# A change to a kernel

A Trainium2 kernel in raw Bass. Each change is traced through the code before it is run; then its result is given, and at the end why.

## The inputs

From the reference program:

~~~python
kernel_name = 'mk_vit_tower_postln_d2_tok_img1024_r4_d6d796'
~~~

The reference program's inputs, by name, type and shape:

~~~text
x: float32 [16, 96, 96, 3]
L0_tok_W_proj: float32 [256, 768]
L0_tok_b_proj: float32 [256]
L0_tok_pos_emb: float32 [36, 256]
L0_attn_Wq: float32 [256, 256]
L0_attn_Wk: float32 [64, 256]
L0_attn_Wv: float32 [64, 256]
L0_attn_W1: float32 [1024, 256]
L0_attn_W2: float32 [256, 1024]
L0_ffn_fast_b: float32 [16, 16]
L0_ffn_w_fc: float32 [1024, 256]
L0_ffn_w_proj: float32 [256, 1024]
L0_ffn_u: float32 [1024, 16]
L0_ffn_v: float32 [16, 256]
L0_ffn_gate: float32 []
L1_attn_Wqkv: float32 [256, 768]
L1_attn_Wout: float32 [256, 256]
L1_ffn_ln_w: float32 [256]
L1_ffn_ln_b: float32 [256]
L1_ffn_router_w: float32 [256, 8]
L1_ffn_gate_w: float32 [8, 256, 512]
L1_ffn_up_w: float32 [8, 256, 512]
L1_ffn_down_w: float32 [8, 512, 256]
L1_ffn_sh_gate: float32 [256, 512]
L1_ffn_sh_up: float32 [256, 512]
L1_ffn_sh_down: float32 [512, 256]
~~~

## The kernel

This version passes the check below. Parts that the changes do not touch are left out, as marked.

~~~python
from contextlib import ExitStack
import numpy as np
import concourse.bass as bass
from concourse import mybir
ALU = mybir.AluOpType
ACT = mybir.ActivationFunctionType
F32 = mybir.dt.float32
F32R = mybir.dt.float32r
BF16 = mybir.dt.bfloat16
I32 = mybir.dt.int32
AX = mybir.AxisListType
P = 128
IMAGES = 16
SEQ = 36
TOK = IMAGES * SEQ
HALF = TOK // 2
PAD = 608
D = 256
DC = D // P
PATCH = 768
PC = PATCH // P
HID = 1024
HC = HID // P
HD = 16
KVW = 4 * HD
RANK = 16
TILE = 96
NT = TOK // TILE
TH = NT // 2
EXPERTS = 8
INNER = 512
IC = INNER // P
# ... lines 33 to 35 left out
SLOTS = EXPERTS
STEPS = TOK // PART - 1
assert SLOTS * PART >= TOK - PART
SETS = 4
EPS = 1e-5
# ... lines 41 to 44 left out
CONST = {}
# ... lines 46 to 51 left out
def program(nc, patches, w_patch, patch_bias, pos, qkv0, w1, w2, w_fc, w_proj, u, v, fast_b, gate, qkv1, w_out,
            ln_w, ln_b, ln_w_row, ln_b_row, router, experts, shared, consts, out):
    ctx = ExitStack()
    with ctx:
        def sb(name, shape, dt=F32):
            return ctx.enter_context(nc.sbuf_tensor(name, shape, dt))
        def sem(name):
            return ctx.enter_context(nc.semaphore(name))
# ... lines 60 to 74 left out
        pat_sb = under(6, 0, PC, TOK)
# ... lines 76 to 80 left out
        w1_sb = nc.alloc_sbuf_tensor_at("w1_sb", [P, DC, HID], F32, offset=next_place())
# ... lines 82 to 90 left out
        wo_sb = sb("wo_sb", [P, DC, D])
# ... lines 92 to 100 left out
        osb = late[:, 1536:2560].rearrange("p (n r d) -> p n r d", n=2, r=2)
# ... lines 102 to 105 left out
        oT = sb("oT", [P, DC, TOK])
# ... lines 107 to 132 left out
        ident, ones = const("ident"), const("ones")
# ... lines 134 to 136 left out
        smax, srec = sm(32), sm(32)
# ... lines 138 to 140 left out
        mhalf, rstd2 = sm(NT), sm(TH)
# ... lines 142 to 146 left out
        yrow = late[:, NT * D:NT * D + SLOTS * D].rearrange("p (a b) -> p a b", a=SLOTS)
        empty = late[:, NT * D + NT * ROW:NT * D + NT * ROW + ROW]
        sflat = soft[:, :, :, :].rearrange("p a b c -> p (a b c)")
        slot_x = sflat[:, 0:SLOTS * ROW].rearrange("p (a b) -> p a b", a=SLOTS)
        xsT = sflat[:, SLOTS * ROW:SLOTS * ROW + 2 * DC * SLOT].rearrange("p (n c t) -> p n c t", n=2, c=DC)
        shmid = big[:, 0:IC * TOK].rearrange("p (a b) -> p a b", a=IC)
        _b = IC * TOK
        mids = big[:, _b:_b + 2 * INNER].rearrange("p (n a) -> p n a", n=2)
        hmT = oT[:, :, :].rearrange("p a b -> p (a b)")[:, 0:2 * INNER].rearrange("p (n c t) -> p n c t", n=2, c=IC)
        lg, gt8, ohot, tmp8 = sm(48), sm(48), sm(48), sm(48)
        half, q4, ratio, here1, here2, ids8 = sm(TH), sm(TH), sm(NT), sm(NT), sm(NT), sm(SLOTS)
# ... lines 158 to 160 left out
        eslot = sm(SLOTS)
        ystats, ymv, yrstd = sm(6), sm(2 * SLOTS), sm(SLOTS)
        posi = sb("posi", [P, NT], I32)
        eint = sb("eint", [P, SLOTS], I32)
        wk = sb("wk", [P, SLOTS * EXPERTS])
        yidx = sb("yidx", [P, SLOTS], I32)
        bidx = sb("bidx", [P, SLOTS], I32)
        ps = ctx.enter_context(nc.psum_tensor("ps", [P, 8, 512], F32))
# ... lines 169 to 175 stand in the diff
        dve_step = sem("dve_step")
        embedded = sem("embedded")
        h_ready = sem("h_ready")
        pads_zero = sem("pads_zero")
        qk_done = sem("qk_done")
        w_grouped = sem("w_grouped")
# ... lines 182 to 188 left out
        k_ready = sem("k_ready")
        k_ready2 = sem("k_ready2")
        s_done = sem("s_done")
        s_sub = sem("s_sub")
        s_exp = sem("s_exp")
        ring_full = sem("ring_full")
# ... lines 195 to 200 stand in the diff
        hi_ready = sem("hi_ready")
        sq_ready = sem("sq_ready")
        x_hi_ready = sem("x_hi_ready")
        x_lo_ready = sem("x_lo_ready")
        t_hi_ready = sem("t_hi_ready")
# ... lines 206 to 209 left out
        mid_ready = sem("mid_ready")
        down_done = sem("down_done")
# ... lines 212 to 241 left out
        slot_ld = [sem(f"slot_ld{s}") for s in range(SLOTS)]
        xs_done, xs_out = sem("xs_done"), sem("xs_out")
        gu_done, th_done, mids_ready = sem("gu_done"), sem("th_done"), sem("mids_ready")
        gated = sem("gated")
        hmT_done, hmT_out = sem("hmT_done"), sem("hmT_out")
        y_done, y_sum = sem("y_done"), sem("y_sum")
        y_var, y_rstd, y_fin = sem("y_var"), sem("y_rstd"), sem("y_fin")
        y_st = [sem(f"y_st{i}") for i in range(2)]
        base_out = sem("base_out")
        base_ld = [sem(f"base_ld{s}") for s in range(SLOTS)]
# ... lines 252 to 261 left out
        def model(n, H):
            return 4 + 2 * H if n < 2 else 6 * H
        def normed(n, H):
            return 4 + 2 * H if n < 2 else 2 + 2 * H
        def shared_bank(t):
            return (2, 4, 6, 3, 5, 7)[t]
        def up_bank(i, g):
            return (4 if i == 1 else 6 if i % 2 else 0) + g
        def third(H, m):
# ... lines 271 to 276 stand in the diff
            return 3 if n < 2 else 4
        def raw_at(n):
            return 3 * n if n < 2 else 6 + 4 * (n - 2)
        def raw_bank(n, i):
            return (5 + i) if n == 1 else i
# ... lines 282 to 285 left out
        ring = {}
        for _layer in range(2):
            _steps = [("v", _layer, _s) for _s in range(SETS if _layer else 1)]
            for _s in range(SETS):
                _n = SETS * _layer + _s
# ... lines 291 to 293 left out
            _steps.append(("o", SETS * _layer + SETS - 1))
            for _step in _steps:
                ring[_step] = len(ring)
        def ring_bank(*step):
            return 4 + ring[step] % 2
        def values_at(n):
            return ring[("v", n // SETS, n % SETS if n >= SETS else n // 2)] + 1
        def h_at(stage, H):
            return 4 * stage + 2 * H + 2
        @block.sync
        def _(sp):
            def half_images(H, j):
# ... lines 306 to 314 stand in the diff
            for j in range(3):
                half_images(1, j)
            sp.dma_start(cst[:], consts).then_inc(L["consts"], 16)
            for dst, src in ((u_sb[:], u), (v_sb[:], v), (fb_sb[:], fast_b),
                             (gate_sb[:], gate), (lnw[:], ln_w), (lnb[:], ln_b), (router_sb[:], router)):
                sp.dma_start(dst, src).then_inc(L["small"], 16)
            sp.dma_start(fc_nat, w_fc).then_inc(L["fc"], 16)
            sp.dma_start(w1_sb[:], w1).then_inc(L["w1"], 16)
            sp.wait_ge(o_done, SETS)
            sp.dma_start(w2_sb[:], w2).then_inc(L["w2"], 16)
            sp.dma_start(proj_nat, w_proj).then_inc(L["proj"], 16)
            sp.dma_start(qkv1_sb[:], qkv1).then_inc(L["qkv1"], 16)
            sp.dma_start(wo_sb[:], w_out).then_inc(L["wo"], 16)
            for e in (0, 1, None, 2, 6, 7, 3, 4, 5):
                if e is None:
                    sp.wait_ge(tern_done, 4)
                    sp.dma_start(sh[:], shared).then_inc(L["shared"], 16)
                    continue
                if e == 2:
                    sp.wait_ge(down_done, 8)
                if e == 3:
                    sp.wait_ge(o_done, 2 * SETS)
                sp.dma_start(ex[:, e * EW:(e + 1) * EW], experts[e]).then_inc(in_ex[e], 16)
            sp.wait_ge(zero_ready, 2)
            for s in range(SLOTS):
                sp.dma_start(slot_in[s * SLOT:(s + 1) * SLOT, :], empty).then_inc(slots_zero, 16)
            sp.wait_ge(scattered, 16 * NT)
            for s in range(SLOTS):
                sp.dma_start(slot_x[:, s, :], slot_in[s * SLOT:(s + 1) * SLOT, :]).then_inc(slot_ld[s], 16)
            for H in range(2):
                sp.wait_ge(base_ready, TH * H + TH)
                sp.dma_start(base_rows[H * HALF:(H + 1) * HALF, :].rearrange("(t p) d -> p t d", p=TILE),
                             tm[0:TILE, TH * H:TH * H + TH, :]).then_inc(base_out, 16)
            sp.wait_ge(y_st[0], 16 * (SLOTS // 2))
            sp.wait_ge(y_st[1], 16 * (SLOTS // 2))
        @block.gpsimd
        def _(pool):
# ... lines 352 to 355 left out
            nc.gpsimd.memset(mhalf, -0.5).then_inc(consts_set, 1)
# ... lines 357 to 364 left out
            pool.wait_ge(L["consts"], 16)
            nc.gpsimd.tensor_copy(mask_bf[:, 0:P], ident).then_inc(mask_ready, 1)
# ... lines 367 to 373 left out
            pool.wait_ge(o_done, SETS)
            nc.gpsimd.memset(fb4[:, :, :], 0.0).then_inc(fb_zero, 1)
            pool.wait_ge(fb_zero, 1)
            pool.wait_ge(L["small"], 16 * 7)
            nc.gpsimd.tensor_copy(fb4[:, :, 0:RANK],
                                  fb_sb[:, :].unsqueeze(1).to_broadcast([RANK, 4, RANK])).then_inc(fb_ready, 1)
# ... lines 380 to 382 left out
            for i in range(2 * HC):
                pool.wait_ge(relu_ready, i + 1)
                if i >= 4:
                    pool.wait_ge(mid_ready, 2 * HC + i - 3)
                nc.gpsimd.tensor_tensor(squares[:, i % 4, :], relus[:, i % 4, :], relus[:, i % 4, :],
                                        ALU.mult).then_inc(sq_ready, 1)
            rsqrt(2)
            pool.wait_ge(up_done, 4 * HC)
            pool.wait_ge(mid_ready, 4 * HC)
            nc.gpsimd.memset(vflat[:, 0:512], 0.0).then_inc(v_again, 1)
            pool.wait_ge(v_again, 1)
            for hh in range(2):
                nc.gpsimd.memset(v17[64 * hh:64 * hh + 64, 0, 0:2, hh:16:2, HD:HD + 1], 1.0).then_inc(v_ones, 1)
                pool.wait_ge(v_ones, hh + 3)
            rsqrt(3)
            pool.wait_ge(down_done, 8)
# ... lines 399 to 412 left out
            pool.wait_ge(o_done, 2 * SETS)
# ... lines 414 to 416 left out
            pool.wait_ge(ring_full, ring[("o", 2 * SETS - 1)] + 1)
# ... lines 418 to 422 left out
            pool.wait_ge(slots_zero, 16 * SLOTS)
# ... lines 424 to 431 left out
            pool.wait_ge(scattered, 16 * NT)
            pool.wait_ge(slots_zero, 16 * SLOTS)
            for s in range(SLOTS):
                pool.indirect_dma_start(yrow[:, s, :], None, base_rows,
                                        bass.IndirectOffsetOnAxis(ap=bidx[:, s:s + 1], axis=0)
# ... lines 437 to 443 stand in the diff
                                        yrow[:, s, :], None, bounds_check=TOK - 1,
                                        oob_is_err=False).then_inc(y_st[s % 2], 16)
        @block.scalar
        def _(act):
            def rope_in(layer, H):
                n = 2 * layer + H
                for i in range(chunks_of(n)):
                    act.wait_ge(qk_done, raw_at(n) + i + 1)
                    nc.scalar.activation(raws[H][:, i * HALF:(i + 1) * HALF], ps[:, raw_bank(n, i), 0:HALF], ACT.Copy,
                                         scale=0.25 if i < 2 else 1.0).then_inc(raw_out, 1)
            def v_in_grouped(H):
                if H == 0:
                    act.wait_ge(v_ones, 2)
                act.wait_ge(ring_full, ring[("v", 0, H)] + 1)
                for q in range(2):
                    for hh in range(2):
                        src = ps[64 * q:64 * q + SEQ, ring_bank("v", 0, H), 0:4 * KVW].rearrange("p (a c) -> p a c", c=HD)
                        dst = v17[64 * hh:64 * hh + SEQ, q, 4 * H:4 * H + 4, :, 0:HD].rearrange(
                            "p r (k b e) d -> p (r k) b e d", k=4, b=2)
                        last = nc.scalar.activation(dst[:, :, :, hh, :],
                                                    src.unsqueeze(2).to_broadcast([SEQ, 16, 2, HD]), ACT.Copy)
                last.then_inc(ring_free, 1)
            def v_in(s):
                if s == 0:
                    act.wait_ge(v_ones, 4)
                act.wait_ge(ring_full, ring[("v", 1, s)] + 1)
# ... lines 470 to 475 left out
                last.then_inc(ring_free, 1)
            def softmax_exp(n):
                for h in range(2):
                    act.wait_ge(s_sub, 2 * n + h + 1)
                    x = soft[:, n % 2, 16 * h:16 * h + 16, 0:SEQ]
                    nc.scalar.activation(x, x, ACT.Exp).then_inc(s_exp, 1)
            def weights_in(n):
                for r in range(4):
                    act.wait_ge(ring_full, ring[("p", n, r)] + 1)
# ... lines 485 to 487 left out
                    nc.scalar.activation(pT[:, 4 * r:4 * r + 4, :, :], src, ACT.Copy).then_inc(ring_free, 1)
            def heads_out(n):
                s = n % SETS
                act.wait_ge(ring_full, ring[("o", n)] + 1)
                nc.scalar.activation(oT[:, :, s * 4 * SEQ:(s + 1) * 4 * SEQ].rearrange("p c (b i) -> p c b i", i=SEQ),
                                     bank(ring_bank("o", n)).rearrange("p (c b i) -> p c b i", c=DC, b=4)[:, :, :, 0:SEQ],
                                     ACT.Copy).then_inc(ring_free, 1)
# ... lines 495 to 499 left out
            def first_tanh(i):
                act.wait_ge(up_done, i + 1)
# ... lines 502 to 537 left out
            for k in range(PC):
                act.dma_start(wp_sb[:, k, :], w_patch[:, k, :]).then_inc(L[f"wp{k}"], 16)
            act.dma_start(qkv0_sb, qkv0).then_inc(L["qkv0"], 16)
            act.wait_ge(L["qkv0"], 16)
            for i, at in enumerate((0, 32, D)):
                src = qkv0_sb[:, :, at - at % D:at - at % D + D].rearrange("p k (g h) -> p k g h", g=4)
                nc.scalar.activation(qk0_sb[:, :, i * P:(i + 1) * P].rearrange("p k (g h) -> p k g h", g=4),
                                     src[:, :, :, at % D:at % D + 32], ACT.Copy).then_inc(w_grouped, 1)
# ... lines 546 to 551 left out
            def ternary_out(r):
# ... lines 553 to 557 left out
                nc.scalar.activation(dst, bank(r % 4), ACT.Copy).then_inc(tern_out, 1)
            def x_high(H):
                for m in range(2):
                    act.wait_ge(fm_done, 2 * H + m + 1)
                    nc.scalar.activation(x_hi[:, m, cols(H)], ps[:, 4 + 2 * H + m, 0:HALF],
                                         ACT.Copy).then_inc(x_hi_ready, 1)
            for r in range(2):
                act.wait_ge(u_done, r + 1)
                nc.scalar.activation(uT[:, r * 512:(r + 1) * 512], bank(r), ACT.Copy).then_inc(u_out, 1)
# ... lines 567 to 571 left out
            def low_rank(H):
                act.wait_ge(t_done, 2 * H + 1)
                nc.scalar.activation(t1[:, cols(H)], ps[0:RANK, 4 + 2 * H, 0:HALF], ACT.Copy).then_inc(t1_ready, 1)
            def high_part(H):
                act.wait_ge(t_done, 2 * H + 2)
                nc.scalar.activation(t4[:, cols(H)], ps[:, 5 + 2 * H, 0:HALF], ACT.Copy).then_inc(t_hi_ready, 1)
# ... lines 578 to 580 left out
            for i in range(2 * HC):
                act.wait_ge(up_done, 2 * HC + i + 1)
# ... lines 583 to 595 left out
            def shared_tanh(i):
                act.wait_ge(up_done, 4 * HC + 2 * i + 1)
                nc.scalar.activation(shmid[:, i % IC, cols(i // IC)], ps[:, up_bank(i, 0), 0:HALF], ACT.Tanh,
                                     scale=0.5).then_inc(sh_act, 1)
            def experts_rows(pair):
                act.wait_ge(xe_done, pair + 1)
                for t in (2 * pair, 2 * pair + 1):
                    nc.scalar.activation(xe[0:TILE, t, 0:D], ps[0:TILE, xe_bank(t), (t % 2) * D:(t % 2) * D + D],
                                         ACT.Copy, scale=score[0:TILE, t:t + 1]).then_inc(xe_ready, 1)
# ... lines 605 to 611 left out
            for i in range(2, 2 * IC):
                shared_tanh(i)
            def tokens_out(s):
# ... lines 615 to 617 left out
                nc.scalar.activation(xsT[:, s % 2, :, :], bank(0)[:, 0:2 * SLOT].rearrange("p (c t) -> p c t", c=DC),
                                     ACT.Copy).then_inc(xs_out, 1)
            def gate_tanh(s):
                act.wait_ge(gu_done, s + 1)
                if s >= 2:
                    act.wait_ge(hmT_done, s - 1)
                nc.scalar.activation(mids[:, s % 2, :], bank(1 + 2 * (s % 2)), ACT.Tanh, scale=0.5).then_inc(th_done, 1)
            tokens_out(0)
# ... lines 626 to 636 stand in the diff
                    tokens_out(s + 2)
        @block.vector
        def _(dve):
            chain = [0]
            def link(ins):
                chain[0] += 1
                ins.then_inc(dve_step, 1)
                dve.wait_ge(dve_step, chain[0])
            V = nc.vector
            def embedding(H, m):
                dve.wait_ge(embedded, 2 * H + m + 1)
                V.scalar_tensor_tensor(
                    hT[:, m, cols(H)].rearrange("p (b t) -> p b t", t=SEQ),
                    ps[:, 4 + 2 * H + m, 0:HALF].rearrange("p (b t) -> p b t", t=SEQ), pbias[:, m:m + 1],
                    pos_sb[:, m, :].unsqueeze(1).to_broadcast([P, 8, SEQ]), ALU.add, ALU.add).then_inc(h_ready, 1)
            V.memset(blank[:], 0.0).then_inc(blank_zero, 1)
            dve.wait_ge(L["bias"], 32)
            embedding(0, 0)
            embedding(0, 1)
            def ternary_scale(nat, half, nhalf, scale, name):
                dve.wait_ge(L[name], 16)
                link(V.tensor_reduce(scale, nat, AX.X, ALU.add, apply_absolute_value=True))
                link(V.tensor_scalar(scale, scale, 1.0 / nat.shape[2], 1e-5, ALU.mult, ALU.max))
                V.tensor_scalar(half, scale, 0.5, None, ALU.mult)
                link(V.tensor_scalar(nhalf, scale, -0.5, None, ALU.mult))
            def ternary(nat, half, nhalf, b, scratch_read):
                n = nat.shape[2]
                at = (b % 2) * n if n < HID else 0
                scratch = below[:, at:at + n]
# ... lines 666 to 671 left out
            def rope_swap(n):
# ... lines 673 to 677 left out
                V.stream_shuffle(swp[:, 0:w], raws[n % 2][:, 0:w],
                                 [(i // HD) * HD + (i + HD // 2) % HD for i in range(32)]).then_inc(swapped, 1)
            def rope_sin(n):
                dve.wait_ge(swapped, n + 1)
                dve.wait_ge(L["consts"], 16)
                a = chunks_of(n) * 8
                s4 = swp[:, 0:a * SEQ].rearrange("p (a t) -> p a t", t=SEQ)
                V.tensor_tensor(s4, s4, const("sin").unsqueeze(1).to_broadcast([P, a, SEQ]),
                                ALU.mult).then_inc(sin_done, 1)
            def rope_cos(n):
                a = chunks_of(n) * 8
                r4 = raws[n % 2][:, 0:a * SEQ].rearrange("p (a t) -> p a t", t=SEQ)
                V.tensor_tensor(r4, r4, const("cos").unsqueeze(1).to_broadcast([P, a, SEQ]),
                                ALU.mult).then_inc(cos_done, 1)
            def rope_add(n):
# ... lines 693 to 697 left out
                V.tensor_tensor(k, k, swp[:, 2 * HALF:w], ALU.add).then_inc(k_roped, 1)
                if n == 2:
                    dve.wait_ge(down_done, 8)
                V.tensor_tensor(qT[:, :, cols(n % 2)], raw[:, 0:2 * HALF].rearrange("p (a t) -> p a t", a=2),
                                swp[:, 0:2 * HALF].rearrange("p (a t) -> p a t", a=2), ALU.add).then_inc(roped, 1)
                dve.wait_ge(k_roped, n + 1)
            def rope_k(layer, H):
                c = DC if layer else 1
                V.tensor_scalar(k2[:, 0:c, 0, cols(H)], keys(layer, H), const("odd")[:, 0:1], None,
                                ALU.mult).then_inc(k_ready, 1)
            def scores_max(n):
                dve.wait_ge(s_done, n + 1)
                link(V.tensor_reduce(smax.rearrange("p (g h) -> p g h", g=4),
                                     ps[:, 0:4, 0:8 * SEQ].rearrange("p g (h j) -> p g h j", j=SEQ), AX.X, ALU.max))
                if n >= 2:
                    dve.wait_ge(ring_full, ring[("p", n - 2, 3)] + 1)
                if n == 0:
                    dve.wait_ge(vb_zero, 2)
                for h in range(2):
                    part = slice(16 * h, 16 * h + 16)
                    V.tensor_tensor(soft[:, n % 2, part, 0:SEQ].rearrange("p (g h) j -> p g h j", g=2),
                                    ps[:, 2 * h:2 * h + 2, 0:8 * SEQ].rearrange("p g (h j) -> p g h j", j=SEQ),
                                    smax[:, part].rearrange("p (g h) -> p g h", g=2).unsqueeze(3).to_broadcast(
                                        [P, 2, 8, SEQ]), ALU.subtract).then_inc(s_sub, 1)
            def scores_norm(n):
                o17 = ps[:, 6:8, 0:16 * (HD + 1)].rearrange("p r (h d) -> p r h d", d=HD + 1)
                dve.wait_ge(o_done, n + 1)
# ... lines 725 to 733 stand in the diff
                rope_sin(n)
                if layer == 0:
                    embedding(1, 0)
                rope_cos(n)
                rope_add(n)
# ... lines 739 to 773 left out
            def first_gate(i):
                dve.wait_ge(up_act, i + 1)
                m = mid[:, i % HC, cols(i // HC)]
                V.scalar_tensor_tensor(m, m, 1.0, ps[:, i % 4, 0:HALF], ALU.add, ALU.mult).then_inc(mid_ready, 1)
            def residual(n, H, scale=None):
                for m in range(2):
                    dve.wait_ge(down_done, 4 * n + 2 * H + m + 1)
                    s = 1.0 if scale is None else scale(m)
                    V.scalar_tensor_tensor(xT[:, m, cols(H)], ps[:, model(n, H) + m, 0:HALF], s, hT[:, m, cols(H)],
                                           ALU.mult, ALU.add).then_inc(x_ready, 1)
            def moments(src, n, twice=False):
# ... lines 785 to 793 left out
                V.tensor_scalar(veps[0:TILE, :], mv[0:TILE, 1:2 * TH:2], EPS, None, ALU.add).then_inc(var_ready, 1)
# ... lines 795 to 812 left out
            def moments_twice(H):
# ... lines 814 to 821 left out
                V.scalar_tensor_tensor(q4[0:TILE, :], veps2[0:TILE, :], 4.0, veps[0:TILE, :], ALU.mult,
                                       ALU.mult).then_inc(q4_ready, 1)
            def norm_twice(H):
                dve.wait_ge(o_done, 2 * SETS)
# ... lines 826 to 830 left out
            def feature_major(n, H):
                for m in range(2):
                    dve.wait_ge(fm_done, 4 * n + 2 * H + m + 1)
                    V.tensor_copy(hT[:, m, cols(H)], ps[:, 4 + 2 * H + m, 0:HALF]).then_inc(h_ready, 1)
            def x_low(H):
                for m in range(2):
                    dve.wait_ge(x_hi_ready, 2 * H + m + 1)
                    V.tensor_tensor(x_lo[:, m, cols(H)], ps[:, 4 + 2 * H + m, 0:HALF],
                                    x_hi[:, m, cols(H)].bitcast(F32), ALU.subtract).then_inc(x_lo_ready, 1)
# ... lines 840 to 845 left out
            def square_low(i):
# ... lines 847 to 849 left out
                V.tensor_tensor(r_lo[r], squares[:, i % 4, :], r_hi[r].bitcast(F32),
                                ALU.subtract).then_inc(mid_ready, 1)
            attention(0)
            dve.wait_ge(L["small"], 16 * 7)
# ... lines 854 to 865 left out
            whole = u_sb[:, :, :].unsqueeze(2).to_broadcast(B4)
            u_hi, u_lo = u4[:, :, 0:2, 0:RANK].bitcast(F32R), u4[:, :, 2:4, 0:RANK].bitcast(F32R)
            link(V.tensor_copy(u_hi, whole))
            V.tensor_tensor(u_lo, whole, u4[:, :, 0:2, 0:RANK], ALU.subtract).then_inc(u_ready, 1)
# ... lines 870 to 892 left out
            def shared_gate(i):
# ... lines 894 to 896 left out
                dve.wait_ge(up_done, 4 * HC + 2 * i + 2)
                V.scalar_tensor_tensor(m, m, 0.5, ps[:, up_bank(i, 1), 0:HALF], ALU.mult,
                                       ALU.mult).then_inc(mid_ready, 1)
            def experts_input(H):
                for m in range(2):
                    dve.wait_ge(fm_done, 8 + 2 * H + m + 1)
                    V.tensor_scalar(hT[:, m, cols(H)], ps[:, third(H, m), 0:HALF], lnw[:, m:m + 1],
                                    lnb[:, m:m + 1], ALU.mult, ALU.add).then_inc(h_ready, 1)
# ... lines 905 to 928 left out
            V.tensor_scalar(score[0:TILE, :], score[0:TILE, :], 1.0, 0.5, ALU.add, ALU.mult).then_inc(score_ready, 1)
# ... lines 930 to 954 left out
            link(V.scalar_tensor_tensor(first[0:TILE, :], npart[0:TILE, :], 1.0, first[0:TILE, :], ALU.min, ALU.mult))
            V.tensor_tensor(posi[0:TILE, :], posf[0:TILE, :], first[0:TILE, :], ALU.add).then_inc(pos_ready, 1)
            link(V.tensor_tensor(send, sstart, nslot, ALU.add))
            ws = wk[:, :].rearrange("p (s e) -> p s e", e=EXPERTS)
            link(V.tensor_tensor(ws, const("slot").unsqueeze(2).to_broadcast([P, SLOTS, EXPERTS]),
                                 send.unsqueeze(1).to_broadcast([P, SLOTS, EXPERTS]), ALU.is_ge))
            link(V.tensor_reduce(eslot, ws, AX.X, ALU.add))
            V.tensor_scalar(eint[:, :], eslot, float(EXPERTS - 1), None, ALU.min).then_inc(pos_ready, 1)
            for i in range(2, 2 * IC):
                shared_gate(i)
            def base(t):
                dve.wait_ge(shdown_done, t + 1)
                V.scalar_tensor_tensor(tm[0:TILE, t, :], xn[0:TILE, t, :], ratio[0:TILE, t:t + 1],
                                       ps[0:TILE, shared_bank(t), 0:D], ALU.mult, ALU.add).then_inc(base_ready, 1)
# ... lines 969 to 971 left out
            def slot_rows():
                for s in range(SLOTS):
                    dve.wait_ge(slot_ld[s], 16)
                back = slot_x[:, :, D:ROW].rearrange("p s o -> p (s o)")
                link(V.scalar_tensor_tensor(ids8, back, float(TOK), const("slot"), ALU.is_ge, ALU.mult))
                V.tensor_scalar(bidx[:, :], back, float(TOK - 1), None, ALU.min)
                V.scalar_tensor_tensor(yidx[:, :], ids8, float(SLOT), back, ALU.mult,
                                       ALU.add).then_inc(yidx_ready, 1)
            def slot_norm(s):
                y = yrow[:, s, :]
                dve.wait_ge(base_ld[s], 16)
                dve.wait_ge(y_done, s + 1)
# ... lines 984 to 992 stand in the diff
            slot_rows()
# ... lines 994 to 1002 stand in the diff
        @block.tensor
        def _(pe):
# ... lines 1005 to 1011 stand in the diff
                    last.then_inc(embedded, 1)
            def keep_warm(n, into):
# ... lines 1014 to 1020 stand in the diff
            for k in range(2):
                embed(1, 0, k)
            def second_half():
                for k in range(2, PC):
                    embed(1, 0, k)
                for k in range(PC):
                    embed(1, 1, k)
            def projections(layer, H, w, stage):
# ... lines 1029 to 1034 left out
                for i in range(chunks_of(n)):
                    for k in range(DC):
                        last = mm(ps[:, raw_bank(n, i), 0:HALF], w[:, k, i * P:(i + 1) * P], hT[:, k, cols(H)],
                                  start=(k == 0), stop=(k == DC - 1))
                    last.then_inc(qk_done, 1)
            def grouped_values(w, H):
                into = ring_place("v", 0, H)
                for b in range(8 * H, 8 * H + 8):
                    at = (b // 2 - 4 * H) * KVW
                    for k in range(DC):
                        last = mm(ps[64 * (b % 2):64 * (b % 2) + SEQ, into, at:at + KVW],
# ... lines 1046 to 1048 left out
            def ring_place(*step):
                if ring[step] >= 2:
                    pe.wait_ge(ring_free, ring[step] - 1)
                return ring_bank(*step)
            def set_values(s):
                into = ring_place("v", 1, s)
                for r in range(2):
                    for q in range(2):
                        b = 4 * s + 2 * r + q
                        for k in range(DC):
                            last = mm(ps[64 * q:64 * q + SEQ, into, r * D:(r + 1) * D],
                                      hT[:, k, SEQ * b:SEQ * b + SEQ], qkv1_sb[:, k, 2 * D:3 * D],
                                      start=(k == 0), stop=(k == DC - 1))
# ... lines 1062 to 1070 stand in the diff
                    for c in range(DC):
                        for q in range(2):
                            b = 4 * s + 2 * r + q
                            at = (2 * r + c) * 2 * SEQ
                            for g in range(4):
                                rows = slice(32 * g, 32 * g + 32)
                                last = mm(ps[64 * q:64 * q + SEQ, g, at:at + 2 * SEQ],
                                          qT[rows, c, SEQ * b:SEQ * b + SEQ],
                                          k2[rows, c if n >= SETS else 0, :, SEQ * b:SEQ * b + SEQ],
                                          start=False, stop=(r == 1 and c == 1))
                last.then_inc(s_done, 1)
            def weights(n):
                for r in range(4):
                    into = bank(ring_place("p", n, r))
                    pe.wait_ge(s_exp, 2 * n + 1 + r // 2)
                    for j in range(4):
                        t = 4 * r + j
                        last = tr(into[:, j * P:(j + 1) * P],
                                  soft[:, n % 2, 2 * t:2 * t + 2, :].rearrange("p a b -> p (a b)"), ident)
# ... lines 1090 to 1102 stand in the diff
                                at = (2 * t + q) * SEQ
                                last = mm(ps[64 * q:64 * q + 64, 6 + r, h * (HD + 1):(h + 2) * (HD + 1)],
                                          pflat[:, at:at + 64], v17[:, q, 2 * s + r, h:h + 2, :],
# ... lines 1106 to 1114 stand in the diff
                last.then_inc(ring_full, 1)
            def attention(layer, w, stage, between, before_last, in_last=None):
                n0 = SETS * layer
                projections(layer, 0, w, stage)
                if layer == 0:
                    grouped_values(qkv0_sb, 0)
# ... lines 1121 to 1161 left out
            def down(n, H, w, src, depth, wait, chunks=(0, 1)):
                for m in chunks:
                    for k in range(depth):
                        if m == 0:
                            wait(k)
                        last = mm(ps[:, model(n, H) + m, 0:HALF], w[:, k, m * P:(m + 1) * P], src[:, k, cols(H)],
                                  start=(k == 0), stop=(k == depth - 1))
                    last.then_inc(down_done, 1)
            def token_major(n, H):
                pe.wait_ge(x_ready, 4 * n + 2 * H + 2)
                for t in range(TH):
                    for m in range(2):
                        at = (t % 2) * D + m * P
                        last = tr(ps[0:TILE, model(n, H) + t // 2, at:at + P],
                                  xT[:, m, H * HALF + t * TILE:H * HALF + (t + 1) * TILE], ident)
                last.then_inc(tm_done, 1)
            def back(n, H, src):
                for m in range(2):
                    for t in range(TH):
                        last = tr(ps[:, third(H, m) if n == 2 else normed(n, H) + m, t * TILE:(t + 1) * TILE],
                                  src[0:TILE, TH * H + t, m * P:(m + 1) * P], ident[0:TILE, 0:TILE])
                    last.then_inc(fm_done, 1)
            pe.wait_ge(L["qkv0"], 16)
            def first_up(i):
                H, m = i // HC, i % HC
                if i >= 4:
                    pe.wait_ge(mid_ready, i - 3)
                for k in range(DC):
                    last = mm(ps[:, i % 4, 0:HALF], w1_sb[:, k, m * P:(m + 1) * P], oT[:, k, cols(H)],
                              start=(k == 0), stop=(k == DC - 1))
                last.then_inc(up_done, 1)
            def first_chunks():
                pe.wait_ge(L["w1"], 16)
                pe.wait_ge(ring_free, ring[("o", 1)] + 1)
                pe.wait_ge(s_sub, 2 * SETS)
                for i in range(4):
                    first_up(i)
            attention(0, qk0_sb, 0, second_half, first_chunks)
# ... lines 1200 to 1207 stand in the diff
            down(0, 1, w2_sb, mid, HC, lambda k: pe.wait_ge(mid_ready, HC + k + 1), chunks=(0,))
            token_major(0, 0)
            down(0, 1, w2_sb, mid, HC, lambda k: None, chunks=(1,))
            pe.wait_ge(u_ready, 1)
            for r in range(2):
                for j in range(4):
                    last = tr(bank(r)[:, j * P:(j + 1) * P], u4[:, 4 * r + j, :, :].rearrange("p g r -> p (g r)"),
                              ident)
                last.then_inc(u_done, 1)
            def transpose_ternary(r):
# ... lines 1218 to 1222 left out
                for j in range(4):
# ... lines 1224 to 1229 left out
                    last = tr(ps[:, r % 4, j * P:(j + 1) * P], src, ident)
# ... lines 1231 to 1260 left out
            def u_part(i):
                m, H = i % HC, i // HC
                pe.wait_ge(t_lo_ready, 2 * H + 2)
                mm(ps[:, i % 4, 0:HALF], uT[:, m * P:(m + 1) * P], t4[:, cols(H)], start=False,
                   stop=True).then_inc(up_done, 1)
            def down_part(H, k):
                pe.wait_ge(mid_ready, (2 + H) * HC + k + 1)
                for m in range(DC):
# ... lines 1269 to 1271 left out
                    if k == HC - 1:
                        last.then_inc(down_done, 1)
# ... lines 1274 to 1306 left out
            pe.wait_ge(L["qkv1"], 16)
            def first_half_out():
                pe.wait_ge(L["wo"], 16)
                pe.wait_ge(ring_free, ring[("o", SETS + 1)] + 1)
                pe.wait_ge(s_sub, 4 * SETS)
# ... lines 1312 to 1319 stand in the diff
            def shared_up(i):
                H, m = i // IC, i % IC
                pe.wait_ge(h_ready, h_at(3, H))
                if i >= 2:
                    pe.wait_ge(mid_ready, 4 * HC + i - 1)
                for g, at in ((0, GATE0), (1, UP0)):
                    for k in range(DC):
                        last = mm(ps[:, up_bank(i, g), 0:HALF],
                                  sh[:, at + k * INNER + m * P:at + k * INNER + (m + 1) * P], hT[:, k, cols(H)],
                                  start=(k == 0), stop=(k == DC - 1))
                    last.then_inc(up_done, 1)
            def shared_down(t):
                for k in range(IC):
                    last = mm(ps[0:TILE, shared_bank(t), 0:D], shmid[:, k, t * TILE:(t + 1) * TILE],
                              sh[:, DOWN0 + k * D:DOWN0 + (k + 1) * D], start=(k == 0), stop=(k == IC - 1))
                last.then_inc(shdown_done, 1)
            def route(H):
                pe.wait_ge(h_ready, h_at(3, H))
                for t in range(TH * H, TH * H + TH):
                    for k in range(DC):
                        last = mm(ps[0:TILE, 3, t * EXPERTS:(t + 1) * EXPERTS], hT[:, k, t * TILE:(t + 1) * TILE],
                                  router_sb[:, k, :], start=(k == 0), stop=(k == DC - 1))
                last.then_inc(route_done, 1)
            def rows_back(pair):
                for t in (2 * pair, 2 * pair + 1):
                    for m in range(DC):
                        at = (t % 2) * D + m * P
                        last = tr(ps[0:TILE, xe_bank(t), at:at + P], hT[:, m, t * TILE:(t + 1) * TILE], ident)
                last.then_inc(xe_done, 1)
            route(0)
            pe.wait_ge(L["shared"], 16)
# ... lines 1351 to 1357 left out
            pe.wait_ge(mid_ready, 4 * HC + 2)
# ... lines 1359 to 1372 left out
            pe.wait_ge(mid_ready, 4 * HC + IC)
# ... lines 1374 to 1376 left out
            pe.wait_ge(mid_ready, 4 * HC + 2 * IC)
# ... lines 1378 to 1381 left out
            expert = [None] * SLOTS
            def slot_tokens(s):
                pe.wait_ge(slot_ld[s], 16)
                if s:
                    pe.wait_ge(xs_out, s)
                for c in range(DC):
                    last = tr(bank(0)[:, c * P:(c + 1) * P], slot_x[:, s, c * P:(c + 1) * P], ident)
                last.then_inc(xs_done, 1)
            def slot_up(s, part):
                steps = [(g, at, k) for g, at in ((0, GATE0), (1, UP0)) for k in range(DC)]
                if part == 0:
                    expert[s] = pe.value_load(eint[0:1, s:s + 1], min_val=0, max_val=EXPERTS - 1)
                    pe.wait_ge(xs_out, s + 1)
                    if s >= 2:
                        pe.wait_ge(mids_ready, s - 1)
# ... lines 1397 to 1399 left out
                for g, at, k in steps:
                    into, begin = bank(1 + 2 * (s % 2) + g), at + k * INNER
                    mm(into[0:PART, :], xsT[:, s % 2, k, 0:PART], ex[:, bass.ds(expert[s] * EW + begin, INNER)],
                       start=(k == 0), stop=(k == DC - 1))
                    last = mm(into[PART:SLOT, :], xsT[:, s % 2, k, PART:SLOT],
                              ex[:, s * EW + begin:s * EW + begin + INNER], start=(k == 0), stop=(k == DC - 1))
# ... lines 1406 to 1422 stand in the diff
                    last = mm(bank(6)[PART:SLOT, 0:D], hmT[:, s % 2, k, PART:SLOT],
                              ex[:, s * EW + begin:s * EW + begin + D], start=(k == 0), stop=(k == IC - 1))
                last.then_inc(y_done, 1)
# ... lines 1426 to 1435 stand in the diff
                slot_middle(s)
                if s + 1 < SLOTS:
                    slot_up(s + 1, 1)
                if s + 2 < SLOTS:
                    slot_tokens(s + 2)
# ... lines 1441 to 1443 left out
def constants():
    c = np.zeros((P, CONSTS), np.float32)
    def put(name, a):
        at, n = CONST[name]
        c[:, at:at + n] = a
    p = np.arange(P)[:, None]
    freq = (np.float32(1.0) / np.float32(10000.0) ** (np.arange(0, HD, 2, dtype=np.float32) / np.float32(HD)))
    ang = np.arange(SEQ, dtype=np.float32)[None, :] * freq[p[:, 0] % (HD // 2)][:, None]
    put("ident", np.eye(P))
    put("cos", np.cos(ang))
    put("sin", np.sin(ang) * np.where(p % HD < HD // 2, -1.0, 1.0))
    put("odd", (p // HD % 2 == np.arange(2)[None, :]))
# ... lines 1456 to 1460 left out
    put("slot", np.arange(SLOTS)[None, :])
# ... lines 1462 to 1473 left out
        return np.repeat(a(w).reshape(4, HD, D), 4, axis=0).reshape(D, D).T
# ... lines 1475 to 1513 left out
~~~

## The check

Each version is built for the chip and then run in the instruction-level simulator with its race detector on. The run must end, and the outputs must be finite and agree with the reference within bounds. A version can fail by a data race, a semaphore race, a deadlock, NaN or inf, wrong values, a read of memory that it has not written, or a refusal by the build. The simulator fills memory that was never written with NaN and refuses most reads of bytes that still belong to an earlier tile.

## Change 1, to the kernel above

~~~diff
--- before.py
+++ after.py
@@ -169,7 +169,7 @@
         def bank(i):
             return ps[:, i, :]
         L = {n: sem("in_" + n) for n in (
-            "patches0", "patches1", "patches2", "patches3", "patches4", "patches5", "patches6", "wp0", "wp1", "wp2",
+            "patches0", "patches1", "patches2", "patches3", "patches4", "patches5", "wp0", "wp1", "wp2",
             "wp3", "wp4", "wp5", "bias", "small", "consts", "qkv0",
             "w1", "w2", "fc", "proj", "qkv1", "wo", "shared")}
         in_ex = [sem(f"in_ex{e}") for e in range(EXPERTS)]
@@ -195,6 +195,7 @@
         ring_free = sem("ring_free")
         o_done = sem("o_done")
         o_norm = sem("o_norm")
+        o_half = sem("o_half")
         up_done = sem("up_done")
         up_act = sem("up_act")
         relu_ready = sem("relu_ready")
@@ -271,6 +272,10 @@
             return 2 + m if H == 0 else (2, 6)[m]
         def xe_bank(t):
             return (2, 4, 3)[t // 2]
+        def halves(s):
+            return 2 if s == SLOTS - 1 else 1
+        def middle_bank(part):
+            return 0 if part else 5
         def cols(H):
             return slice(H * HALF, (H + 1) * HALF)
         def chunks_of(n):
@@ -306,9 +311,7 @@
                 sp.dma_start(pat_sb[:, 2 * j:2 * j + 2, cols(H)],
                              patches[2 * j:2 * j + 2, :, cols(H)].rearrange("k p t -> p k t")
                              ).then_inc(L[f"patches{3 * H + j}"], 16)
-            for c in range(2):
-                sp.dma_start(pat_sb[:, c, cols(0)], patches[c, :, cols(0)]).then_inc(L["patches6" if c else "patches0"], 16)
-            for j in range(1, 3):
+            for j in range(3):
                 half_images(0, j)
             sp.dma_start(pbias[:], patch_bias).then_inc(L["bias"], 16)
             sp.dma_start(pos_sb[:], pos).then_inc(L["bias"], 16)
@@ -437,7 +440,7 @@
                                         ).then_inc(base_ld[s], 16)
             for s in range(SLOTS):
                 pool.wait_ge(y_var, s + 1)
-                nc.gpsimd.tensor_tensor(yrstd[:, s:s + 1], ymv[:, 2 * s + 1:2 * s + 2], mhalf[:, 0:1],
+                nc.gpsimd.tensor_scalar(yrstd[:, s:s + 1], ymv[:, 2 * s + 1:2 * s + 2], EPS, -0.5, ALU.add,
                                         ALU.pow).then_inc(y_rstd, 1)
                 pool.wait_ge(y_fin, s + 1)
                 pool.indirect_dma_start(out, bass.IndirectOffsetOnAxis(ap=yidx[:, s:s + 1], axis=0),
@@ -626,11 +629,14 @@
             gate_tanh(0)
             tokens_out(1)
             for s in range(SLOTS):
-                act.wait_ge(hmT_done, s + 1)
                 if s >= 2:
                     act.wait_ge(y_done, s - 1)
-                nc.scalar.activation(hmT[:, s % 2, :, :], bank(5).rearrange("p (c t) -> p c t", c=IC),
-                                     ACT.Copy).then_inc(hmT_out, 1)
+                n = IC // halves(s)
+                for part in range(halves(s)):
+                    act.wait_ge(hmT_done, s + part + 1)
+                    nc.scalar.activation(hmT[:, s % 2, part * n:(part + 1) * n, :],
+                                         bank(middle_bank(part))[:, 0:n * P].rearrange("p (c t) -> p c t", c=n),
+                                         ACT.Copy).then_inc(hmT_out, 1)
                 if s + 1 < SLOTS:
                     gate_tanh(s + 1)
                 if s + 2 < SLOTS:
@@ -725,9 +731,13 @@
                 link(V.reciprocal(srec.rearrange("p (r h) -> p r h", r=2).unsqueeze(3), o17[:, :, :, HD:HD + 1]))
                 if n >= 2:
                     dve.wait_ge(ring_full, ring[("o", n - 2)] + 1)
-                V.tensor_tensor(osb[:, n % 2, :, :].rearrange("p r (h d) -> p r h d", d=HD), o17[:, :, :, 0:HD],
-                                srec.rearrange("p (r h) -> p r h", r=2).unsqueeze(3).to_broadcast([P, 2, 16, HD]),
-                                ALU.mult).then_inc(o_norm, 1)
+                whole = srec.rearrange("p (r h) -> p r h", r=2).unsqueeze(3).to_broadcast([P, 2, 16, HD])
+                into = osb[:, n % 2, :, :].rearrange("p r (h d) -> p r h d", d=HD)
+                if n == 2 * SETS - 1:
+                    V.tensor_tensor(into[:, 0], o17[:, 0, :, 0:HD], whole[:, 0], ALU.mult).then_inc(o_half, 1)
+                    V.tensor_tensor(into[:, 1], o17[:, 1, :, 0:HD], whole[:, 1], ALU.mult).then_inc(o_norm, 1)
+                else:
+                    V.tensor_tensor(into, o17[:, :, :, 0:HD], whole, ALU.mult).then_inc(o_norm, 1)
             def attention(layer):
                 n, n0 = 2 * layer, SETS * layer
                 rope_swap(n)
@@ -984,9 +994,7 @@
                 V.tensor_tensor(y, bank(6)[:, 0:D], y, ALU.add).then_inc(y_sum, 1)
                 dve.wait_ge(y_sum, s + 1)
                 link(V.bn_stats(ystats, y))
-                link(V.bn_aggr(ymv[:, 2 * s:2 * s + 2], ystats))
-                var = ymv[:, 2 * s + 1:2 * s + 2]
-                V.tensor_scalar(var, var, EPS, None, ALU.add).then_inc(y_var, 1)
+                V.bn_aggr(ymv[:, 2 * s:2 * s + 2], ystats).then_inc(y_var, 1)
                 dve.wait_ge(y_rstd, s + 1)
                 V.tensor_scalar(y, y, ymv[:, 2 * s:2 * s + 1], yrstd[:, s:s + 1], ALU.subtract,
                                 ALU.mult).then_inc(y_fin, 1)
@@ -994,9 +1002,13 @@
             for s in range(SLOTS):
                 dve.wait_ge(th_done, s + 1)
                 h = mids[:, s % 2, :]
-                V.scalar_tensor_tensor(h, h, 1.0, bank(1 + 2 * (s % 2)), ALU.add, ALU.mult).then_inc(gated, 1)
-                dve.wait_ge(gated, s + 1)
-                V.scalar_tensor_tensor(h, h, 0.5, bank(2 + 2 * (s % 2)), ALU.mult, ALU.mult).then_inc(mids_ready, 1)
+                for part in range(halves(s)):
+                    at = slice(part * INNER // halves(s), (part + 1) * INNER // halves(s))
+                    V.scalar_tensor_tensor(h[:, at], h[:, at], 1.0, bank(1 + 2 * (s % 2))[:, at], ALU.add,
+                                           ALU.mult).then_inc(gated, 1)
+                    dve.wait_ge(gated, s + part + 1)
+                    V.scalar_tensor_tensor(h[:, at], h[:, at], 0.5, bank(2 + 2 * (s % 2))[:, at], ALU.mult,
+                                           ALU.mult).then_inc(mids_ready, 1)
                 if s:
                     slot_norm(s - 1)
             slot_norm(SLOTS - 1)
@@ -1005,7 +1017,7 @@
             mm, tr = nc.tensor.matmul, nc.tensor.transpose
             def embed(H, m, k):
                 pe.wait_ge(L[f"wp{k}"], 16)
-                pe.wait_ge(L["patches6" if H == 0 and k == 1 else f"patches{3 * H + k // 2}"], 16)
+                pe.wait_ge(L[f"patches{3 * H + k // 2}"], 16)
                 last = mm(ps[:, 4 + 2 * H + m, 0:HALF], wp_sb[:, k, m * P:(m + 1) * P], pat_sb[:, k, cols(H)],
                           start=(k == 0), stop=(k == PC - 1))
                 if k == PC - 1:
@@ -1014,7 +1026,7 @@
                 for j in range(n):
                     mm(bank(into), blank[:, 0:P], blank[:], start=True, stop=True)
             pe.wait_ge(blank_zero, 1)
-            keep_warm(7, 0)
+            keep_warm(8, 0)
             for k in range(PC):
                 for m in range(DC):
                     embed(0, m, k)
@@ -1062,9 +1074,9 @@
                 last.then_inc(ring_full, 1)
             def scores(n):
                 s = n % SETS
-                if n % SETS:
-                    pe.wait_ge(s_sub, 2 * n)
                 for g in range(4):
+                    if n % SETS and g % 2 == 0:
+                        pe.wait_ge(s_sub, 2 * n - 1 + g // 2)
                     mm(ps[:, g, 0:8 * SEQ], mask_bf[:, 0:P],
                        mask_bf[:, P:P + SEQ].unsqueeze(1).to_broadcast([P, 8, SEQ]), start=True, stop=False)
                 for r in range(2):
@@ -1090,13 +1102,13 @@
                     last.then_inc(ring_full, 1)
             def values(n):
                 s = n % SETS
-                pe.wait_ge(ring_free, max(ring[("p", n, 3)] + 1, values_at(n)))
                 pe.wait_ge(p_pad, 1)
                 if n:
                     pe.wait_ge(o_norm, n)
-                for r in range(2):
-                    for c in range(DC):
-                        for g in range(4):
+                for g in range(4):
+                    pe.wait_ge(ring_free, max(ring[("p", n, g)] + 1, values_at(n)))
+                    for r in range(2):
+                        for c in range(DC):
                             t = 4 * g + 2 * r + c
                             h = 8 * c + 2 * g if n >= SETS else 4 * g + 2 * c
                             for q in range(2):
@@ -1106,9 +1118,12 @@
                                           start=True, stop=True)
                 last.then_inc(o_done, 1)
             def heads(n):
-                pe.wait_ge(o_norm, n + 1)
                 into = bank(ring_place("o", n))
                 for r in range(2):
+                    if n == 2 * SETS - 1 and r == 0:
+                        pe.wait_ge(o_half, 1)
+                    else:
+                        pe.wait_ge(o_norm, n + 1)
                     for c in range(DC):
                         at = c * 2 * P + r * P
                         last = tr(into[:, at:at + P], osb[:, n % 2, r, c * P:(c + 1) * P], ident)
@@ -1200,8 +1215,16 @@
             for i in range(4, HC):
                 first_up(i)
             heads(SETS - 1)
-            pe.wait_ge(ring_free, ring[("o", SETS - 1)] + 1)
-            for i in range(HC, 2 * HC):
+            pe.wait_ge(mid_ready, HC - 2)
+            for s in range(2, SETS):
+                pe.wait_ge(ring_free, ring[("o", s)] + 1)
+                for m in range(2):
+                    for k in range(DC):
+                        last = mm(ps[:, m, (s - 2) * 4 * SEQ:(s - 1) * 4 * SEQ], w1_sb[:, k, m * P:(m + 1) * P],
+                                  oT[:, k, s * 4 * SEQ:(s + 1) * 4 * SEQ], start=(k == 0), stop=(k == DC - 1))
+                    if s == SETS - 1:
+                        last.then_inc(up_done, 1)
+            for i in range(HC + 2, 2 * HC):
                 first_up(i)
             pe.wait_ge(L["w2"], 16)
             down(0, 0, w2_sb, mid, HC, lambda k: pe.wait_ge(mid_ready, k + 1))
@@ -1312,8 +1335,15 @@
                 down(2, 0, wo_sb, oT, DC, lambda k: None)
             attention(1, qkv1_sb, 2, second_half_back, first_half_out, lambda: token_major(2, 0))
             heads(2 * SETS - 1)
-            pe.wait_ge(ring_free, ring[("o", 2 * SETS - 1)] + 1)
-            down(2, 1, wo_sb, oT, DC, lambda k: None)
+            for s in range(2, SETS):
+                pe.wait_ge(ring_free, ring[("o", SETS + s)] + 1)
+                of = slice((s - 2) * 4 * SEQ, (s - 1) * 4 * SEQ)
+                for m in range(DC):
+                    for k in range(DC):
+                        last = mm(ps[:, model(2, 1) + m, of], wo_sb[:, k, m * P:(m + 1) * P],
+                                  oT[:, k, s * 4 * SEQ:(s + 1) * 4 * SEQ], start=(k == 0), stop=(k == DC - 1))
+                    if s == SETS - 1:
+                        last.then_inc(down_done, 1)
             pe.wait_ge(xn_ready, 1)
             back(2, 0, xn)
             token_major(2, 1)
@@ -1406,17 +1436,21 @@
                 if part:
                     last.then_inc(gu_done, 1)
             def slot_middle(s):
-                pe.wait_ge(mids_ready, s + 1)
                 if s:
                     pe.wait_ge(hmT_out, s)
-                for c in range(IC):
-                    last = tr(bank(5)[:, c * P:(c + 1) * P], mids[:, s % 2, c * P:(c + 1) * P], ident)
-                last.then_inc(hmT_done, 1)
+                n = IC // halves(s)
+                for part in range(halves(s)):
+                    pe.wait_ge(mids_ready, s + part + 1)
+                    for c in range(n):
+                        at = (part * n + c) * P
+                        last = tr(bank(middle_bank(part))[:, c * P:(c + 1) * P], mids[:, s % 2, at:at + P], ident)
+                    last.then_inc(hmT_done, 1)
             def slot_down(s):
-                pe.wait_ge(hmT_out, s + 1)
                 if s:
                     pe.wait_ge(y_sum, s)
                 for k in range(IC):
+                    if k % (IC // halves(s)) == 0:
+                        pe.wait_ge(hmT_out, s + 1 + k // (IC // halves(s)))
                     begin = DOWN0 + k * D
                     mm(bank(6)[0:PART, 0:D], hmT[:, s % 2, k, 0:PART], ex[:, bass.ds(expert[s] * EW + begin, D)],
                        start=(k == 0), stop=(k == IC - 1))
@@ -1426,10 +1460,10 @@
             slot_tokens(0)
             shared_down(NT - 1)
             pe.wait_ge(base_ready, NT - 2)
+            slot_tokens(1)
             slot_up(0, 0)
             slot_up(0, 1)
             pe.wait_ge(base_ready, NT)
-            slot_tokens(1)
             for s in range(SLOTS):
                 if s + 1 < SLOTS:
                     slot_up(s + 1, 0)
~~~

### Trace

1. Hunks in order.
 - L: the semaphore patches6 is dropped.
 - o_half is added.
 - halves(s) and middle_bank(part) are added (banks 5 and 0).
 - sync: patches 0 and 1 load as one DMA on patches0.
 - Pool: yrstd is computed from EPS and -0.5 immediates.
 - ACT slot loop: hmT is written in halves for slot 7.
 - DVE scores_norm: n = 7 is split into o_half and o_norm.
 - DVE slot_norm: bn_aggr increments y_var itself.
 - DVE slot loop: the gate is split for slot 7.
 - PE embed waits, and keep_warm(8).
 - scores: waits on s_sub per pair of banks.
 - values: g is outermost, with a ring_free wait per g.
 - heads: o_half or o_norm per r.
 - First up product, second half: split over sets 2 and 3 (banks 0, 1).
 - down(2, 1): split over sets (banks 6, 7).
 - slot_middle, slot_down: halves.
 - slot_tokens(1) is issued before slot_up(0, 0).

2. Patches. half_images(0, 0) fills pat_sb chunks 0 and 1 and adds 16 to patches0. embed(0, m, 0) and embed(0, m, 1) wait on `patches{3*H + k//2}` = patches0 >= 16. One DMA per semaphore, and the full 16 means landed. Embedding is covered, and an eighth warm-up matmul only repeats writes to bank 0.

3. slot_norm. Is the epsilon lost? Pool now computes (var + EPS) ^ -0.5 on SBUF operands after y_var >= s+1, which bn_aggr raises on completion. DVE waits y_rstd before reading the mean, so that read also follows bn_aggr. The same value results.

4. scores, n = 1: g = 0 waits s_sub >= 1, and g = 2 waits s_sub >= 2. The first subtraction (h = 0) reads banks 0:2 and raises s_sub to 1; the second reads banks 2:4. The max over all four banks is finished before either, through link. PE on banks 0 and 1 and DVE on 2 and 3 are different banks, so this is ordered.

5. Slot 7 counts. Gate: gated waits 8 and 9, mids_ready 8 and 9. PE: hmT_out >= 7, then mids_ready 8 (bank 5) and 9 (bank 0), hmT_done 8 and 9. ACT: waits 8 and 9, hmT_out 8 and 9. slot_down waits 8 at k = 0 and 9 at k = 2. Is bank 0 free? Its previous reader is tokens_out(7), which makes xs_out 8, and slot_up(7, 0) waits xs_out >= 8. hmT half 1 was last read by slot 5, and ACT waits y_done >= 6. The counts close.

6. slot_tokens(1) earlier: it waits slot_ld[1] and xs_out >= 1, which tokens_out(0) gives with no need of slot_up. ACT's next step, gate_tanh(0), needs gu_done 1, which PE reaches without waiting for tokens_out(1). No cycle arises.

7. heads(7): r = 0 waits o_half 1, r = 1 waits o_norm 8, each matching the osb half it reads. For other n both trips wait o_norm n+1. down(2, 1): set 2 waits ring_free for o6, but its banks 6 and 7 are also read by DVE's normalisation of n = 7. heads(7), issued before on PE, has waited o_norm 8, so those reads are finished. Columns are 0:144 and 144:288, and down_done rises once per m.

8. Up product, i = 8 and 9: the banks need mid_ready 5 and 6, and the wait is HC-2 = 6. Columns are 288:432 and 432:576 of oT. The second `start=True` in a bank clears bits and not data, as the Trainium skill's PSUM page states, and the first column group is already closed. up_done gains two, as before.

9. values. The removed line waited once for `ring[("p", n, 3)] + 1`, so all four copies into pT were finished. Now the trip for g waits only for copy g. The operand is `pflat[:, at:at + 64]` with `at = (2 * t + q) * SEQ`. Copy r writes `pT[:, 4*r:4*r+4, :, :]`, which in the flat pitch of 36 is columns 288r to 288r+288. Does a trip stay inside its copy?
 - g = 0, t = 3, q = 1: at = 252, read 252:316. Copy 0 ends at 288, so 288:316 belongs to copy 1.
 - g = 1, t = 7, q = 1: at = 540, read 540:604, of which 576:604 belongs to copy 2.
 - g = 2, t = 11, q = 1: at = 828, read 828:892, of which 864:892 belongs to copy 3.
 - g = 3, t = 15, q = 1: at = 1116, read to 1180, past 1152 into the tail, whose guard is the p_pad wait.
 The reach of 64 columns rather than 36 crosses into the next copy for each of the first three groups.

10. Does another wait order these? ring_place waits ring_free >= ring[step] - 1. For p3 that means copy 1 is out. The g = 0 crossing is therefore covered if weights(n) precedes values(n) on PE. For g = 1 the crossing needs copy 2, while p3's ring_place plus the g = 1 wait give only copy 1. In a set where an "o" step directly follows p3 in the ring and is placed between, its ring_place would give copy 2, but the g = 2 crossing still needs copy 3. values_at(n) does not help: in layer 1 the v steps stand first in the ring, and for n = 0 v is step 0. p_pad and o_norm say nothing of copy 3. The issue order in attention is left out (lines 1121 to 1161); at n = 0 there is no earlier "o" step to lend a wait. PE and ACT are independent engines ordered only by semaphores, so ACT's copy 3 (and copy 2 at n = 0) writes bytes that a PE matmul reads with nothing between them.

11. Consequence: the crossing columns feed output partitions 36 to 63 of the q = 1 quadrant pair, which are padding rows, so the kept values need not change. The access itself is still unordered. In the first set pT may also be unwritten there, making an unwritten read or NaN a lesser alternative.

12. Weighing: the counts of steps 2 to 8 close. The values reorder leaves a PE read of pT overlapping an ACT write without order, in the first set by the printed waits. The forecast is a data race on pT in SBUF, ahead of a read of unwritten memory.

Verdict before the run: it fails with a data race (chance of passing: 5 in 100).

### Result

The version was refused by the build.

~~~text
AssertionError: tensor_scalar on nc.gpsimd: op0=add and op1=pow must each be one of bypass, add, subtract, mult, max, min, is_equal, is_gt, is_ge, is_le, is_lt, the Pool engine's TENSOR_SCALAR op set (neuron-cc: NCC_IXCG966 "Instruction engine check failed (Pool)"; a bit-vector op pair is a Vector-engine-only form there, NCC_IBIR766). not_equal and the bit-vector ops run on nc.vector.tensor_scalar; divide, pow, mod and abs_max on neither engine's tensor_scalar
  line 1545, in kernel: program(nc, *args)
  line 353, in program: @block.gpsimd
  line 443, in _: nc.gpsimd.tensor_scalar(yrstd[:, s:s + 1], ymv[:, 2 * s + 1:2 * s + 2], EPS, -0.5, ALU.add,
~~~

## Trying a fix

The build refuses the Pool engine's `tensor_scalar` with op0=add and op1=pow: `pow` is outside that instruction's set, though `add` is inside it. Change 1 replaced a `tensor_tensor` with `ALU.pow` on `mhalf` by this form at line 443, to take the addition of `EPS` off the vector engine. Step 3 checked its arithmetic and not its legality. No other printed `tensor_scalar` on Pool uses `pow`. A repair has to supply `var + EPS` before a legal power. Restoring the vector addition would undo the aim, so Pool adds `EPS` into `yrstd` and then applies the former `tensor_tensor` power. The second instruction reads what the first wrote, so it needs a wait. `y_var` can carry it: two counts per slot, `bn_aggr` giving 2s+1 and Pool's addition 2s+2.

~~~diff
--- before.py
+++ after.py
@@ -440,6 +440,9 @@
                                         ).then_inc(base_ld[s], 16)
             for s in range(SLOTS):
-                pool.wait_ge(y_var, s + 1)
-                nc.gpsimd.tensor_scalar(yrstd[:, s:s + 1], ymv[:, 2 * s + 1:2 * s + 2], EPS, -0.5, ALU.add,
+                pool.wait_ge(y_var, 2 * s + 1)
+                nc.gpsimd.tensor_scalar(yrstd[:, s:s + 1], ymv[:, 2 * s + 1:2 * s + 2], EPS, None,
+                                        ALU.add).then_inc(y_var, 1)
+                pool.wait_ge(y_var, 2 * s + 2)
+                nc.gpsimd.tensor_tensor(yrstd[:, s:s + 1], yrstd[:, s:s + 1], mhalf[:, 0:1],
                                         ALU.pow).then_inc(y_rstd, 1)
                 pool.wait_ge(y_fin, s + 1)
~~~

Both Pool instructions now use operations that the message lists or the passing kernel used. The shared count closes: the next `bn_aggr` follows `y_rstd`, which follows Pool's second wait, and the printed code has no other waiter on `y_var`. The larger risk is hidden until now: steps 9 and 10 find `values` reading 64 columns of `pT` across the next copy, guarded only by the current one. A race there is the likelier outcome. Chance of passing: 14 in 100.

The patched version failed with a data race.

~~~text
RaceCondition: Single-core race (core 0)
READ(late) without proper synchronization with prior op WRITE(late) which is Activation instruction #26, but this READ is only synchronized with Activation instructions through #25.
Prior Instruction I-392 : ACT Activation wait:S[ring_full]>=4 out=[dt.float32@late_set+3136:[[4096, 128], [1, 288]]] in=[dt.float32@ps_set+2560:[[4096, 128], [64, 8], [1, 36]], 0, 1, 0] func=ActivationFunctionType.Copy  update:S[ring_free]++1
Current Instruction I-1715 :  PE Matmult out=[dt.float32@ps_set+265830:[[4096, 64], [1, 34]]] in=[dt.float32@ex_set+16630:[[24576, 128], [1, 34]], dt.float32@late_set+3100:[[4096, 128], [1, 64]]] start_tensor_calc=True stop_tensor_calc=True tile_size=(128, 64) tile_position=(0, 64) 
~~~

### A second try, on top of the first

The first fault is gone: the version builds, and the race of steps 9 and 10 now shows. The matmul I-1715 reads 64 columns from 3100, up to 3164. The prior ACT copy I-392 writes 288 from 3136, and waits `ring_full` >= 4. The overlap is 3136:3164. It matches g = 1, t = 7, q = 1: `at` is 540, the read ends at 604, and copy 2 starts at 576. The wait for trip g, which change 1 moved inside the loop, counts only copy g. A repair can count copy g + 1 before the trips g = 0, 1 and 2; the last trip ends in the tail that `p_pad` guards. Narrowing the operand would leave output rows unwritten, so the wait is the place. `min(g + 1, 3)` keeps the waits per group.

~~~diff
--- before.py
+++ after.py
@@ -1110,5 +1110,5 @@
                     pe.wait_ge(o_norm, n)
                 for g in range(4):
-                    pe.wait_ge(ring_free, max(ring[("p", n, g)] + 1, values_at(n)))
+                    pe.wait_ge(ring_free, max(ring[("p", n, min(g + 1, 3))] + 1, values_at(n)))
                     for r in range(2):
                         for c in range(DC):
~~~

Trip g reads at most columns 288g to 288g + 316, so copies g and g + 1 cover it, and ACT raises `ring_free` in ring order. No wait exceeds what the passing kernel's single wait asked before the same matmuls, so no new deadlock is expected. What remains is a later fault behind this one: the split of slot 7, the `o_half` path or the two split products. Steps 4 to 8 find their counts closed. Chance of passing: 85 in 100.

The patched version passed the check.

The run confirms that Pool's addition and power pass the build with `y_var` at two counts per slot, and that the wait ends the race. The patched version was not run on a chip. The last patch cures it with more order than needed: of a group's eight reads, only t = 4g + 3, q = 1 crosses, so only that read has to wait for copy g + 1, and the other seven need only copy g. "so copies g and g + 1 cover it" is false at g = 3, which reads copy 3 and the tail.

## Why change 1 failed

The assertion on Pool's `tensor_scalar` decides the build: an operation is legal for an engine and an instruction form together. Before the change, the power stood in `tensor_tensor`, with its exponent in the column set by `nc.gpsimd.memset(mhalf, -0.5)`, and the epsilon was added on the Vector engine.

The second rule is that every write that the operand's whole width reaches, padding columns included, must be ordered against the read, by this wait or by another. The single wait for all four copies used to supply this.

On a chip. The build refuses this version, so no program exists and nothing reaches a chip.

The trace in hindsight. Step 3 went wrong. It checked the epsilon and the order of the waits, noted "SBUF operands", and ended with "The same value results". It never asked whether Pool's `tensor_scalar` accepts pow, which the earlier kernel showed only for Pool's `tensor_tensor`. The printed code gave cause for doubt: the earlier kernel filled `mhalf` with -0.5 and passed a column of it as a tensor, although the exponent is one constant.

Step 12 then ranked a run-time race first, though a refusal at the build comes before any race.

The race of steps 9 and 10 was real, and the refusal hid it. Once the version built, the run reported it in the first set at g = 1, where step 10 had said that only copy 1 is covered. That every set has the gap was not shown, since the run stopped at this one and the issue order is left out. The patched version waits one copy further and passes.

To carry over. When a change moves an operation to another instruction form on Pool, check each ALU op of the new form against that engine and form; pow accepted in `tensor_tensor` says nothing about `tensor_scalar`. When one wait is split per group, recount the full width that each group reads.
